# A change to a kernel

A Trainium2 kernel in raw Bass. Each change is traced through the code before it is run; then its result is given, and at the end why.

## The inputs

The reference program's inputs, by name, type and shape:

~~~text
x: float32 [4, 512, 256]
cond_64: float32 [4, 64]
fside_16xSxS_0: float32 [16, 512, 512]
mask_BxS_bk0: bool [4, 512]
L0_cond_wt: float32 [8, 256]
L0_cond_wg: float32 [8, 64]
L0_cond_w_gate: float32 [8, 256, 128]
L0_cond_w_up: float32 [8, 256, 128]
L0_cond_w_down: float32 [8, 128, 256]
L0_cond_sw_gate: float32 [256, 256]
L0_cond_sw_up: float32 [256, 256]
L0_cond_sw_down: float32 [256, 256]
L1_cond_g_in: float32 [256]
L1_cond_null_attn_bias: float32 [16]
L1_cond_Wq: float32 [256, 1024]
L1_cond_Wkv: float32 [256, 128]
L1_cond_Wo: float32 [1024, 256]
L1_cond_g_out: float32 [256]
~~~

## The kernel

This version passes the check below. Parts that the changes do not touch are left out, as marked.

~~~python
from contextlib import ExitStack
import concourse.bass as bass
from concourse import mybir
P = 128
F32 = mybir.dt.float32
F32R = mybir.dt.float32r
BF16 = mybir.dt.bfloat16
U8 = mybir.dt.uint8
I32 = mybir.dt.int32
ALU = mybir.AluOpType
ACT = mybir.ActivationFunctionType
AX_X = mybir.AxisListType.X
AX_XY = mybir.AxisListType.XY
BIG = 1e30
EPS = 1e-5
LEAK = 0.01
CREDIT = 2
def moe_then_attention(nc, x, cond, fside, mask, wt, wg, w_gate, w_up, w_down, sw_gate, sw_up, sw_down,
                       g_in, null_bias, w_q, w_kv, w_o, g_out, out):
    NB, S, H = x.shape
    E = w_gate.shape[0]
    M = w_gate.shape[2]
    NSH = sw_gate.shape[1] // M
    NU = NSH + E
    G = cond.shape[1]
    NH = fside.shape[0]
    INNER = w_q.shape[1]
    DH = INNER // NH
# ... lines 29 to 40 stand in the diff
        def sem(name):
            return ctx.enter_context(nc.semaphore(name))
# ... lines 43 to 48 stand in the diff
        xtl = sb("xtl", [P, KB, NB * S], F32R)
        wraw = sb("wraw", [P, NU * 3 * 256])
        wqh = sb("wqh", [P, KB, INNER], F32R)
        wql = sb("wql", [P, KB, INNER], F32R)
        wkvh = sb("wkvh", [P, KB, 3 * DH], F32R)
# ... lines 54 to 58 left out
        obuf = sb("obuf", [P, QT, H])
        ident = sb("ident", [P, P])
        identb = sb("identb", [P, P], BF16)
        small = hid[0:8, 1, :]
        wtT = sb("wtT", [P, KB, 8])
# ... lines 64 to 69 stand in the diff
        nbias = sb("nbias", [P, NH])
        gin = sb("gin", [P, KB])
        gout = sb("gout", [P, H])
        oc = sb("oc", [P, H])
        masku = obuf[0:1, 2:4, :].rearrange("p t h -> p (t h)").bitcast(U8)
        maskb = sb("maskb", [1, NB * S], BF16)
        onesb = sb("onesb", [1, P], BF16)
        live4 = sb("live4", [1, QT])
        pow2 = sb("pow2", [1, QT])
        livew = sb("livew", [1, 1])
        livei = sb("livei", [1, 1], I32)
# ... lines 81 to 84 left out
        w3 = sb("w3", [P, NT, 3, E], BF16)
        w3t = sb("w3t", [3 * E, NT * P], BF16)
# ... lines 87 to 97 left out
        with ExitStack() as early:
            wh = early.enter_context(nc.sbuf_tensor("wh", [P, NU, 3, 256], F32R))
            wl = early.enter_context(nc.sbuf_tensor("wl", [P, NU, 3, 256], F32R))
        qt_sb = sb("qt_sb", [P, PAIRS, NB, P])
# ... lines 102 to 107 left out
        yt = xtf[:, 0, :, :]
        xn = xtf[:, 1, :, :].rearrange("p k (t h) -> p (k t) h", h=H)
        wraw_u = wraw[:, :].rearrange("p (u w n) -> p u w n", u=NU, w=3)
# ... lines 111 to 121 stand in the diff
        wq_in = sem("wq_in")
        wo_in = sem("wo_in")
        vec_in = sem("vec_in")
        mask_in = sem("mask_in")
# ... lines 126 to 129 left out
        xt_tr = sem("xt_tr")
        xt_ev = sem("xt_ev")
        xt_high = sem("xt_high")
        xt_low = sem("xt_low")
        routed = sem("routed")
        dve_chain = sem("dve_chain")
        pool_chain = sem("pool_chain")
        w3_ready = sem("w3_ready")
        w3_tr = sem("w3_tr")
        w3_ev = sem("w3_ev")
        wh_done = sem("wh_done")
        wl_done = sem("wl_done")
        wqh_done = sem("wqh_done")
        wql_done = sem("wql_done")
        live_done = sem("live_done")
        g_ready = sem("g_ready")
        g_free = sem("g_free")
        u_ready = sem("u_ready")
        u_free = sem("u_free")
        wb_ready = sem("wb_ready")
        wb_free = sem("wb_free")
# ... lines 151 to 153 left out
        down_done = sem("down_done")
        y_free = sem("y_free")
        m_ready = sem("m_ready")
        m_free = sem("m_free")
# ... lines 158 to 168 left out
        xnl_done = sem("xnl_done")
        ob_ready = sem("ob_ready")
        ob_out = sem("ob_out")
        tiles_set = sem("tiles_set")
        q_ready = sem("q_ready")
        q_evac = sem("q_evac")
# ... lines 175 to 182 left out
        v_evac = sem("v_evac")
        s_ready = sem("s_ready")
        s_added = sem("s_added")
# ... lines 186 to 209 left out
        row_out = sem("row_out")
# ... lines 211 to 216 stand in the diff
                  ob_out)
        def wait_apart(eng, semaphore, value):
            eng.wait_ge(semaphore, value)
            eng.sem_inc(passed, 1)
        def split3(mm, acc, wa, wb_, ra, rb, first, last):
            mm(acc, wa, ra, start=first, stop=False)
            mm(acc, wa, rb, start=False, stop=False)
            return mm(acc, wb_, ra, start=False, stop=last)
        @block.sync
# ... lines 226 to 247 stand in the diff
            sp.dma_start(wq_raw, w_q.rearrange("(k p) n -> p k n", p=P)).then_inc(wq_in, 16)
            kvr = w_kv.rearrange("(k p) n -> p k n", p=P)
# ... lines 250 to 280 stand in the diff
                n[0] += 1
                ins.then_inc(pool_chain, 1)
                pool.wait_ge(pool_chain, n[0])
# ... lines 284 to 308 left out
            def after(b):
                wait_apart(pool, mv_done, (b + 1) * QT)
                pool.tensor_scalar(rstd[:, :], mv[:, :, 1], EPS, None, ALU.add).then_inc(ln_eps, 1)
                pool.wait_ge(ln_eps, b + 1)
                pool.tensor_tensor(rstd[:, :], rstd[:, :], half[:, :], ALU.pow).then_inc(rstd_done, 1)
                pool.wait_ge(oc_done, 1)
# ... lines 315 to 348 stand in the diff
                            for b in range(NB):
# ... lines 350 to 362 left out
                    for b in range(NB):
                        wait_apart(pool, ln_mv, t * NB + b + 1)
                        pool.tensor_scalar(rstd[:, b:b + 1], mv[:, b, 1:2], EPS, None, ALU.add).then_inc(ln_eps, 1)
# ... lines 366 to 372 stand in the diff
            act.dma_start(small[:, H:H + G], wg).then_inc(small_in, 16)
            act.dma_start(small[0:NB, H + P:H + P + G], cond).then_inc(small_in, 16)
            act.dma_start(small[0:NB, H + P + G:H + P + 2 * G], cond).then_inc(small_in, 16)
# ... lines 376 to 380 left out
            act.dma_start(nv1[:, 0:DH], cond[1].partition_broadcast(P)).then_inc(vec_in, 16)
            act.sem_inc(g_free, CREDIT)
            act.sem_inc(y_free, CREDIT)
# ... lines 384 to 403 stand in the diff
                act.wait_ge(down_done, n + 1)
                act.activation(huh[:, s % 2, :], hid[:, s % 2, :], ACT.Copy).then_inc(huh_done, 1)
            def xn_evac(b, k):
# ... lines 407 to 449 stand in the diff
                            act.wait_ge(tiles_set, 2)
                            act.activation(kz[0:DH, :, 0, :], proj_ps[0][0:DH, :].rearrange("p (b t) -> p b t", b=NB),
                                           ACT.Copy).then_inc(kv_evac, 1)
# ... lines 453 to 477 left out
                    for b in range(NB):
                        for i in range(2):
                            act.wait_ge(ot_ready, t * (2 * NB) + 2 * b + i + 1)
# ... lines 481 to 487 stand in the diff
            def link(ins):
                chain[0] += 1
                ins.then_inc(dve_chain, 1)
                dve.wait_ge(dve_chain, chain[0])
# ... lines 492 to 500 left out
            link(dve.tensor_copy(nvc[:, :], condT[:, 1:2].to_broadcast([P, P])))
            link(dve.memset(nkz[:, :], 0.0))
# ... lines 503 to 523 stand in the diff
            dve.wait_ge(consts, 3)
# ... lines 525 to 540 left out
            link(dve.tensor_copy(w3[:, :, 0, :], e_[:, :, :]))
            link(dve.tensor_tensor(c_[:, :, :], e_[:, :, :], w3[:, :, 0, :], ALU.subtract))
# ... lines 543 to 559 stand in the diff
                    .then_inc(hul_done, 1)
# ... lines 561 to 573 left out
            def add_moe(b, i):
                dve.wait_ge(m_ready, b * 4 + 1 + i)
                rows = xtok[:, bass.ds(b * QT + 2 * i, 2), :]
                dve.tensor_tensor(rows, rows, misc_ps[:, :].rearrange("p (t h) -> p t h", t=2), ALU.add)\
                    .then_inc(m_free, 1)
            def stats(b):
                wait_apart(dve, m_free, OC_M + b * 4 + 2)
                for t in range(QT):
                    dve.bn_stats(st6[:, t, :], xtok[:, bass.ds(b * QT + t, 1), :]
                                 .rearrange("p a h -> p (a h)")).then_inc(st_done, 1)
                wait_apart(dve, st_done, (b + 1) * QT)
                for t in range(QT):
                    dve.bn_aggr(mv[:, t, :], st6[:, t, :]).then_inc(mv_done, 1)
            def normalise(b):
                dve.wait_ge(rstd_done, b + 1)
                for t in range(QT):
                    dve.tensor_scalar(xn[:, t, :], xtok[:, bass.ds(b * QT + t, 1), :].rearrange("p a h -> p (a h)"),
                                      mv[:, t, 0:1], rstd[:, t:t + 1], ALU.subtract, ALU.mult).then_inc(xn_done, 1)
            def split_xn(b, k):
                dve.wait_ge(m_free, OC_M + b * 4 + 3 + k)
                dst = xth[:, k, bass.ds(b * S, S)]
                dve.tensor_copy(dst, yt[:, k, :]).then_inc(xnh_done, 1)
                dve.wait_ge(xnh_done, b * 2 + k + 1)
                dve.tensor_tensor(xtl[:, k, bass.ds(b * S, S)], yt[:, k, :], dst.bitcast(F32), ALU.subtract)\
                    .then_inc(xnl_done, 1)
            def experts(b, first):
                for s in range(NU):
# ... lines 601 to 606 stand in the diff
                    dve.wait_ge(leaked, n + 1)
                    if s >= NSH:
                        r = b * E + s - NSH
                        dve.wait_ge(wb_ready, r + 1)
                        dve.tensor_tensor(hid[:, s % 2, :], hid[:, s % 2, :], wb_ps[:, :], ALU.mult)\
                            .then_inc(wb_free, 1)
                        dve.wait_ge(wb_free, r + 2)
# ... lines 614 to 619 stand in the diff
                        if s in (2, 3):
                            add_moe(b - 1, s - 2)
                        if s == 4:
                            stats(b - 1)
                        if s == 5:
# ... lines 625 to 653 stand in the diff
                                for g in range(NG):
                                    dve.wait_ge(pv_ready, j * NW + b * NG + g + 1)
# ... lines 656 to 662 left out
                            for b in range(NB):
                                for g in range(NG):
                                    dve.wait_ge(s_ready, j * NW + b * NG + g + 1)
                                    if g == 0:
                                        if b >= 2:
                                            dve.wait_ge(pt_ready, 1 + j * NW + (b - 1) * NG)
                                        else:
                                            dve.wait_ge(pt_ready, 1 + j * NW)
# ... lines 671 to 677 stand in the diff
                                dve.wait_ge(s_max, j * NB + b + 1)
# ... lines 679 to 709 left out
                    for b in range(NB):
                        n = t * NB + b
                        acc = pv_ps[b % 2][:, 0:H]
# ... lines 713 to 715 left out
                        dve.bn_aggr(mv[:, b, :], st6[:, b, :]).then_inc(ln_mv, 1)
# ... lines 717 to 731 stand in the diff
            tr = nc.tensor.transpose
            pe.sem_inc(down_done, CREDIT)
            pe.wait_ge(consts, 2)
            pe.wait_ge(small_in, 64)
            for k in range(KB):
# ... lines 737 to 770 stand in the diff
                if s == 0:
                    pe.wait_ge(y_free, CREDIT + b * KB)
                for k in range(KB):
                    cols = slice(k * P, (k + 1) * P)
                    ins = split3(mm, y_ps[k][:, :], wh[:, s, 2, cols], wl[:, s, 2, cols],
                                 huh[:, s % 2, :], hul[:, s % 2, :], s == 0, s == NU - 1)
                ins.then_inc(down_done, 1)
# ... lines 778 to 783 left out
            def moe_rows(b, i):
                pe.wait_ge(y_free, CREDIT + (b + 1) * KB)
                pe.wait_ge(m_free, OC_M + b * 4 + i)
                for t in range(2):
                    for k in range(KB):
                        ins = tr(misc_ps[:, t * H + k * P:t * H + (k + 1) * P],
                                 yt[:, k, (2 * i + t) * P:(2 * i + t + 1) * P], ident[:, :])
                ins.then_inc(m_ready, 1)
            def xn_cols(b, k):
                pe.wait_ge(xn_done, (b + 1) * QT)
                pe.wait_ge(m_free, OC_M + b * 4 + 2 + k)
                for t in range(QT):
                    ins = tr(misc_ps[:, t * P:(t + 1) * P], xn[:, t, k * P:(k + 1) * P], ident[:, :])
                ins.then_inc(m_ready, 1)
            def experts(b, first):
                for s in range(NU):
                    n = b * NU + s
                    def product(acc, kind):
                        for k in range(KB):
                            cols = slice(k * M, (k + 1) * M)
                            ins = split3(mm, acc, wh[:, s, kind, cols], wl[:, s, kind, cols],
# ... lines 805 to 811 stand in the diff
                        wait_apart(pe, wb_free, b * E + s - NSH + 1)
                        mm(wb_ps[:, :], sel[:, s - NSH, :], w3t[:, bass.ds(b * S, S)], start=True, stop=True)\
                            .then_inc(wb_ready, 1)
                    pe.wait_ge(u_free, n + 1)
# ... lines 816 to 821 stand in the diff
                        if s in (2, 3):
# ... lines 823 to 870 stand in the diff
                                          lambda kk: wkvl[:, kk, 0:2 * DH], k)
                            ins.then_inc(kv_ready, 1)
                            wait_apart(pe, kv_evac, j * 3 + 3)
                            for b in range(NB):
                                ins = tr(proj_ps[0][:, b * DH:(b + 1) * DH], vt[:, b, :], ident[0:DH, 0:DH])
# ... lines 876 to 883 stand in the diff
                                for i in range(2):
                                    ins = mm(acc[:, i * 2 * P:(i + 1) * 2 * P], qt_sb[:, 2 * g + i, b, :],
# ... lines 886 to 904 left out
                            def weighted(b):
# ... lines 906 to 909 left out
                                values(b, NG - 1)
                            pe.wait_ge(ln_norm, 1 + t * NB)
# ... lines 912 to 919 stand in the diff
                            pe.reg_add(jobs, jobs, 1)
                    j = pe.snap(jobs, min_val=0, max_val=QT * QT)
# ... lines 922 to 933 left out
                    def out_project(b):
                        n = t * NB + b
                        pe.wait_ge(ot_evac, 2 * (n + 1))
                        if b >= 2:
                            pe.wait_ge(ln_norm, 1 + n - 1)
                        for jj in range(PAIRS):
# ... lines 940 to 950 stand in the diff
# ... lines 951 to 966 left out
~~~

## The check

Each version is built for the chip and then run in the instruction-level simulator with its race detector on. The run must end, and the outputs must be finite and agree with the reference within bounds. A version can fail by a data race, a semaphore race, a deadlock, NaN or inf, wrong values, a read of memory that it has not written, or a refusal by the build. The simulator fills memory that was never written with NaN and refuses most reads of bytes that still belong to an earlier tile.

## Change 1, to the kernel above

~~~diff
--- before.py
+++ after.py
@@ -29,12 +29,13 @@
     KB = H // P
     QT = S // P
     NT = NB * QT
+    NC = QT
     PAIRS = NH // 2
     HG = 4
     NG = NH // HG
     D1 = DH + 1
     NW = NB * NG
-    assert M == P and S == 512 and KB == 2 and DH == 64 and NB == 4 and NSH == 2 and NU % 2 == 0 and G == DH
+    assert M == P and S == 512 and KB == 2 and DH == 64 and NB == QT == 4 and NSH == 2 and NU % 2 == 0 and G == DH
     with ExitStack() as ctx:
         def sb(name, shape, dt=F32):
             return ctx.enter_context(nc.sbuf_tensor(name, shape, dt))
@@ -43,6 +44,7 @@
         bank = [ctx.enter_context(nc.psum_tensor(f"bank{i}", [P, 512], F32)) for i in range(8)]
         gate_ps, up_ps, wb_ps, y_ps, misc_ps = bank[0:2], bank[2:4], bank[4], bank[5:7], bank[7]
         logit_ps, pt_ps, pv_ps, proj_ps = bank[0:2], bank[2:4], bank[5:7], (bank[4], bank[7])
+        s_ps = (*logit_ps, *proj_ps)
         xtok = sb("xtok", [P, NT, H])
         xtf = sb("xtf", [P, 2, KB, S])
         xth = sb("xth", [P, KB, NB * S], F32R)
@@ -64,6 +66,7 @@
         wgT = sb("wgT", [G, 8])
         condT = sb("condT", [P, 4])
         gcol = hid[0:G, 0, :].rearrange("p (b t) -> p b t", b=NB)
+        glog = sb("glog", [P, NB, E])
         nkz = sb("nkz", [P, 2])
         nvc = sb("nvc", [P, P])
         nv1 = sb("nv1", [P, D1])
@@ -111,11 +114,9 @@
         bias = wraw[:, 0:NH * P].rearrange("p (h k) -> p h k", h=NH)
         wq_raw = wraw[:, NH * P:NH * P + KB * INNER].rearrange("p (k n) -> p k n", k=KB)
         wkv_raw = wraw[:, NH * P + KB * INNER:NH * P + KB * INNER + KB * 3 * DH].rearrange("p (k n) -> p k n", k=KB)
-        xth_q = xth[:, :, :].rearrange("p k (b s) -> p k b s", b=NB)
-        xtl_q = xtl[:, :, :].rearrange("p k (b s) -> p k b s", b=NB)
-        xtok_q = xtok[:, :, :].rearrange("p (b t) h -> p b t h", b=NB)
         mask_q = maskb[:, :].rearrange("o (b s) -> o b s", b=NB)
-        out_q = out.rearrange("b (t p) h -> b p t h", p=P)
+        out_t = out.rearrange("b (t p) h -> t p b h", p=P)
+        x_t = x.rearrange("b (t p) h -> t p b h", p=P)
         x_in = [sem(f"x_in{b}") for b in range(NB)]
         small_in = sem("small_in")
         w_in = [sem(f"w_in{i}") for i in range(1 + E // 2)]
@@ -211,6 +212,10 @@
         passed = sem("passed")
         block = ctx.enter_context(nc.Block())
         UNIT_IN = [0] * NSH + [1 + e // 2 for e in range(E)]
+        def tile_of(c):
+            return (c + QT - 1) & (QT - 1)
+        def chunk_of(tile):
+            return (tile + 1) & (QT - 1)
         OC_M = 2
         TOT = NB * NU
         primed = (s_added, pt_ready, wo_ready, alpha_done, o_added, on_done, ln_norm, v_evac, pt_evac, row_out,
@@ -226,22 +231,19 @@
         def _(sp):
             for semaphore in primed:
                 sp.sem_inc(semaphore, 1)
-            sp.dma_start(xtok[:, 0:QT, :], x[0].rearrange("(t p) h -> p t h", p=P)).then_inc(x_in[0], 16)
+            for c in range(NC):
+                sp.dma_start(xtok[:, c * NB:(c + 1) * NB, :], x_t[tile_of(c)]).then_inc(x_in[c], 16)
             for kind, src in ((0, sw_gate), (1, sw_up)):
                 for u in range(NSH):
                     sp.dma_start(wraw_u[:, u, kind, :].rearrange("p (k m) -> p k m", k=KB),
                                  src.rearrange("(k p) (u m) -> u p k m", p=P, u=NSH)[u]).then_inc(w_in[0], 16)
             sp.dma_start(wraw_u[:, 0:NSH, 2, :], sw_down.rearrange("(u p) h -> p u h", p=P)).then_inc(w_in[0], 16)
-            sp.dma_start(xtok[:, QT:2 * QT, :], x[1].rearrange("(t p) h -> p t h", p=P)).then_inc(x_in[1], 16)
             for i in range(E // 2):
                 for e in (2 * i, 2 * i + 1):
                     for kind, src in ((0, w_gate), (1, w_up)):
                         sp.dma_start(wraw_u[:, NSH + e, kind, :].rearrange("p (k m) -> p k m", k=KB),
                                      src[e].rearrange("(k p) m -> p k m", p=P)).then_inc(w_in[1 + i], 16)
                     sp.dma_start(wraw_u[:, NSH + e, 2, :], w_down[e]).then_inc(w_in[1 + i], 16)
-                if i < 2:
-                    sp.dma_start(xtok[:, (2 + i) * QT:(3 + i) * QT, :],
-                                 x[2 + i].rearrange("(t p) h -> p t h", p=P)).then_inc(x_in[2 + i], 16)
             sp.dma_start(wo[:, :, :], w_o.rearrange("(j p) h -> p j h", p=P)).then_inc(wo_in, 16)
             sp.wait_ge(wh_done, NU)
             sp.wait_ge(wl_done, NU)
@@ -250,31 +252,28 @@
             sp.dma_start(wkv_raw[:, :, 0:DH], kvr[:, :, DH:2 * DH]).then_inc(wq_in, 16)
             sp.dma_start(wkv_raw[:, :, DH:2 * DH], kvr[:, :, 0:DH]).then_inc(wq_in, 16)
             sp.dma_start(wkv_raw[:, :, 2 * DH:3 * DH], kvr[:, :, 0:DH]).then_inc(wq_in, 16)
-            with sp.Fori(0, NB) as b:
-                sp.wait_ge(ob_ready, b + 1)
-                sp.dma_start(out_q[b], obuf[:, :, :]).then_inc(ob_out, 16)
-            sp.wait_ge(ob_out, 1 + 16 * NB)
             sp.wait_ge(live_done, 1)
             live = sp.value_load(livei[0:1, 0:1], min_val=0, max_val=2 ** QT - 1)
             jobs = sp.alloc_register("sp_jobs")
-            tiles = sp.alloc_register("sp_tiles")
             sp.reg_mov(jobs, 0)
-            sp.reg_mov(tiles, 0)
-            with sp.Fori(0, QT) as q:
+            with sp.Fori(0, QT) as t:
+                q = (QT - 1) - t
                 with sp.If((live & ((2 << q) - 1)) > 0):
-                    with sp.Fori(0, q + 1) as k:
+                    with sp.Fori(0, q + 1) as back:
+                        k = (q - back).with_bounds(min_val=0, max_val=QT - 1)
                         with sp.If(((live >> k) & 1) > 0):
                             j = sp.snap(jobs, min_val=0, max_val=QT * QT)
                             sp.wait_ge(s_added, 1 + j * NW)
                             sp.dma_start(bias, fside[:, bass.ds(q * P, P), bass.ds(k * P, P)]
                                          .rearrange("h p k -> p h k")).then_inc(bias_in, 16)
                             sp.reg_add(jobs, jobs, 1)
-                    t = sp.snap(tiles, min_val=0, max_val=QT)
+                    sp.wait_ge(ob_out, 1 + 16 * NC)
                     for b in range(NB):
                         sp.wait_ge(row_done, t * NB + b + 1)
-                        sp.dma_start(out_q[b][:, bass.ds(q, 1), :], obuf[:, b:b + 1, :]).then_inc(row_out, 16)
+                        sp.dma_start(out_t[bass.ds(q, 1), :, b, :].rearrange("a p h -> p a h"),
+                                     obuf[:, b:b + 1, :]).then_inc(row_out, 16)
                     wait_apart(sp, row_out, 1 + t * (16 * NB) + 16 * NB)
-                    sp.reg_add(tiles, tiles, 1)
+            sp.wait_ge(ob_out, 1 + 16 * NC)
         @block.gpsimd
         def _(pool):
             def link(ins, n=[0]):
@@ -315,34 +314,33 @@
                 pool.wait_ge(ob_out, 1 + b * 16)
                 pool.tensor_tensor(obuf[:, :, :], xtok[:, bass.ds(b * QT, QT), :],
                                    oc[:, :].unsqueeze(1).to_broadcast([P, QT, H]), ALU.add).then_inc(ob_ready, 1)
-            with pool.Fori(0, NB) as b:
-                after(b)
             pool.wait_ge(wqh_done, 2)
             pool.tensor_tensor(wql[:, :, :], wq_raw, wqh[:, :, :].bitcast(F32), ALU.subtract).then_inc(wql_done, 1)
             pool.tensor_tensor(wkvl[:, :, :], wkv_raw, wkvh[:, :, :].bitcast(F32), ALU.subtract).then_inc(wql_done, 1)
+            with pool.Fori(0, NC) as c:
+                after(c)
             pool.wait_ge(down_done, CREDIT + TOT)
             pool.memset(kz[:, :, :, :], 0.0).then_inc(tiles_set, 1)
             pool.memset(v1[:, :, DH:D1], 1.0).then_inc(tiles_set, 1)
             pool.wait_ge(live_done, 1)
             live = pool.value_load(livei[0:1, 0:1], min_val=0, max_val=2 ** QT - 1)
             jobs = pool.alloc_register("pool_jobs")
-            tiles = pool.alloc_register("pool_tiles")
             pool.reg_mov(jobs, 0)
-            pool.reg_mov(tiles, 0)
-            with pool.Fori(0, QT) as q:
+            with pool.Fori(0, QT) as t:
+                q = (QT - 1) - t
                 with pool.If((live & ((2 << q) - 1)) > 0):
-                    t = pool.snap(tiles, min_val=0, max_val=QT)
                     wait_apart(pool, on_done, 1 + t * NB)
                     for b in range(NB):
                         ins = pool.tensor_copy(ost[:, b, :, :], nv1[:, :].unsqueeze(1).to_broadcast([P, NH, D1]))
                     ins.then_inc(o_init, 1)
-                    with pool.Fori(0, q + 1) as k:
+                    with pool.Fori(0, q + 1) as back:
+                        k = (q - back).with_bounds(min_val=0, max_val=QT - 1)
                         with pool.If(((live >> k) & 1) > 0):
                             j = pool.snap(jobs, min_val=0, max_val=QT * QT)
                             wait_apart(pool, bias_in, j * 16 + 16)
-                            with pool.If(k < q):
+                            with pool.If(back > 0):
                                 pool.memset(nop1[:, :], 0.0).then_inc(bias_masked, 1)
-                            with pool.If(k >= q):
+                            with pool.If(back < 1):
                                 pool.affine_select(out=bias, in_=bias, compare_op=ALU.is_ge, fill=-BIG, base=0,
                                                    pattern=[[0, NH], [-1, P]], channel_multiplier=1)\
                                     .then_inc(bias_masked, 1)
@@ -366,7 +364,6 @@
                         pool.wait_ge(ln_eps, NB + t * NB + b + 1)
                         pool.tensor_tensor(rstd[:, b:b + 1], rstd[:, b:b + 1], half[:, 0:1], ALU.pow)\
                             .then_inc(ln_rstd, 1)
-                    pool.reg_add(tiles, tiles, 1)
         @block.scalar
         def _(act):
             act.dma_start(small[:, 0:H], wt).then_inc(small_in, 16)
@@ -384,20 +381,16 @@
             def weight_high(u):
                 act.wait_ge(w_in[UNIT_IN[u]], 16 * (5 if u < NSH else 6))
                 act.activation(wh[:, u, :, :], wraw_u[:, u, :, :], ACT.Copy).then_inc(wh_done, 1)
-            for b in range(NB):
+            for c in range(NC):
                 for k in range(KB):
-                    act.wait_ge(xt_tr, KB * b + k + 1)
-                    if b >= 2 and k == 0:
-                        act.wait_ge(routed, b - 1)
-                        act.wait_ge(xt_low, b - 1)
-                    act.activation(xtf[:, b % 2, k, :], bank[2 * (b % 2) + k][:, :], ACT.Copy).then_inc(xt_ev, 1)
-                if b == 0:
-                    weight_high(0)
-                    weight_high(1)
+                    act.wait_ge(xt_tr, KB * c + k + 1)
+                    if c >= 2 and k == 0:
+                        act.wait_ge(routed, c - 1)
+                        act.wait_ge(xt_low, c - 1)
+                    act.activation(xtf[:, c % 2, k, :], bank[2 * (c % 2) + k][:, :], ACT.Copy).then_inc(xt_ev, 1)
+                weight_high(c)
             act.wait_ge(dve_chain, CENTRED)
             act.activation(rt[1][:, :, :], rt[1][:, :, :], ACT.Exp, scale=0.5).then_inc(routed, 1)
-            for u in range(NSH, NU):
-                weight_high(u)
             def unit_high(b, s):
                 n = b * NU + s
                 act.wait_ge(u_free, n + 1 + CREDIT)
@@ -407,43 +400,62 @@
                 act.wait_ge(m_ready, b * 4 + 3 + k)
                 act.activation(yt[:, k, :], misc_ps[:, :], ACT.Copy, scale=gin[:, k:k + 1]).then_inc(m_free, 1)
             act.wait_ge(vec_in, 64)
-            act.wait_ge(xt_low, NB)
+            act.wait_ge(xt_low, NC)
+            def sum_evac(b):
+                act.wait_ge(down_done, CREDIT + (b + 1) * NU)
+                act.wait_ge(xnl_done, b * 2)
+                for k in range(KB):
+                    act.activation(yt[:, k, :], y_ps[k][:, :], ACT.Copy).then_inc(y_free, 1)
+            def store(b):
+                act.wait_ge(ob_ready, b + 1)
+                act.dma_start(out_t[bass.ds(tile_of(b), 1)].rearrange("a p b h -> p (a b) h"), obuf[:, :, :]).then_inc(ob_out, 16)
             def experts(b, first):
                 for s in range(NU):
                     if s >= 1:
                         unit_high(b, s - 1)
+                    elif not first:
+                        unit_high(b - 1, NU - 1)
                     act.wait_ge(g_ready, b * NU + s + 1)
                     act.wait_ge(hul_done, b * NU + s + 1)
                     act.activation(hid[:, s % 2, :], gate_ps[s % 2][:, :], ACT.Copy).then_inc(g_free, 1)
-                    if s in (6, 7) and not first:
-                        xn_evac(b - 1, s - 6)
-                unit_high(b, NU - 1)
-                act.wait_ge(down_done, CREDIT + (b + 1) * NU)
-                act.wait_ge(xnl_done, b * 2)
-                for k in range(KB):
-                    act.activation(yt[:, k, :], y_ps[k][:, :], ACT.Copy).then_inc(y_free, 1)
+                    if first and s + NC < NU:
+                        weight_high(s + NC)
+                    if first and s == NU - 1:
+                        act.wait_ge(wq_in, 64)
+                        act.activation(wqh[:, :, :], wq_raw, ACT.Copy).then_inc(wqh_done, 1)
+                        act.activation(wkvh[:, :, :], wkv_raw, ACT.Copy).then_inc(wqh_done, 1)
+                    if not first:
+                        if s == 0:
+                            sum_evac(b - 1)
+                        if s in (6, 7):
+                            xn_evac(b - 1, s - 6)
+                        if s == 8:
+                            store(b - 1)
             experts(0, True)
-            with act.Fori(1, NB) as b:
+            with act.Fori(1, NC) as b:
                 experts(b, False)
+            unit_high(NC - 1, NU - 1)
+            sum_evac(NC - 1)
+            def q_evacuate(t):
+                for j in range(PAIRS):
+                    act.wait_ge(q_ready, t * PAIRS + j + 1)
+                    act.activation(qt_sb[:, j, :, :].rearrange("p b t -> p (b t)"), logit_ps[j % 2][:, :], ACT.Copy,
+                                   scale=float(DH) ** -0.5).then_inc(q_evac, 1)
+            q_evacuate(0)
             for k in range(KB):
-                xn_evac(NB - 1, k)
-            act.wait_ge(wq_in, 64)
-            act.activation(wqh[:, :, :], wq_raw, ACT.Copy).then_inc(wqh_done, 1)
-            act.activation(wkvh[:, :, :], wkv_raw, ACT.Copy).then_inc(wqh_done, 1)
+                xn_evac(NC - 1, k)
+            store(NC - 1)
             act.wait_ge(live_done, 1)
             live = act.value_load(livei[0:1, 0:1], min_val=0, max_val=2 ** QT - 1)
             jobs = act.alloc_register("act_jobs")
-            tiles = act.alloc_register("act_tiles")
             act.reg_mov(jobs, 0)
-            act.reg_mov(tiles, 0)
-            with act.Fori(0, QT) as q:
+            with act.Fori(0, QT) as t:
+                q = (QT - 1) - t
                 with act.If((live & ((2 << q) - 1)) > 0):
-                    t = act.snap(tiles, min_val=0, max_val=QT)
-                    for j in range(PAIRS):
-                        act.wait_ge(q_ready, t * PAIRS + j + 1)
-                        act.activation(qt_sb[:, j, :, :].rearrange("p b t -> p (b t)"), proj_ps[j % 2][:, :], ACT.Copy,
-                                       scale=float(DH) ** -0.5).then_inc(q_evac, 1)
-                    with act.Fori(0, q + 1) as k:
+                    with act.If(t > 0):
+                        q_evacuate(t)
+                    with act.Fori(0, q + 1) as back:
+                        k = (q - back).with_bounds(min_val=0, max_val=QT - 1)
                         with act.If(((live >> k) & 1) > 0):
                             j = act.snap(jobs, min_val=0, max_val=QT * QT)
                             act.wait_ge(kv_ready, j + 1)
@@ -481,7 +493,6 @@
                             act.activation(ssb[:, 1, 8 * (b % 2) + 4 * i:8 * (b % 2) + 4 * i + 4, :]
                                            .rearrange("p h t -> p (h t)"), pt_ps[i][:, :], ACT.Copy)\
                                 .then_inc(ot_evac, 1)
-                    act.reg_add(tiles, tiles, 1)
         @block.vector
         def _(dve):
             chain = [0]
@@ -503,21 +514,25 @@
             link(dve.tensor_copy(nkz[0:DH, 0:1], condT[0:DH, 0:1]))
             link(dve.tensor_copy(nkz[DH:P, 1:2], condT[DH:P, 0:1]))
             dve.memset(nv1[:, DH:D1], 1.0).then_inc(small_ev, 1)
-            for b in range(NB):
-                cols = slice(b * S, (b + 1) * S)
-                dve.wait_ge(xt_ev, KB * (b + 1))
-                dve.tensor_copy(xth[:, :, cols], xtf[:, b % 2, :, :]).then_inc(xt_high, 1)
-                dve.wait_ge(xt_high, b + 1)
-                dve.tensor_tensor(xtl[:, :, cols], xtf[:, b % 2, :, :], xth[:, :, cols].bitcast(F32),
+            for c in range(NC):
+                cols = slice(c * S, (c + 1) * S)
+                dve.wait_ge(xt_ev, KB * (c + 1))
+                dve.tensor_copy(xth[:, :, cols], xtf[:, c % 2, :, :]).then_inc(xt_high, 1)
+                dve.wait_ge(xt_high, c + 1)
+                dve.tensor_tensor(xtl[:, :, cols], xtf[:, c % 2, :, :], xth[:, :, cols].bitcast(F32),
                                   ALU.subtract).then_inc(xt_low, 1)
             full = [P, NT, E]
             e_, c_, k_, o_ = rt
-            dve.wait_ge(routed, NB)
-            link(dve.tensor_copy(c_[:, :, :].rearrange("p t e -> p (t e)"), wb_ps[:, 0:NT * E]))
+            dve.wait_ge(routed, NC)
+            link(dve.tensor_copy(glog[:, :, :].rearrange("p b e -> p (b e)"), wb_ps[:, NT * E:(NT + NB) * E]))
+            link(dve.tensor_tensor(c_[:, :, :].rearrange("p (c b) e -> p c (b e)", b=NB),
+                                   wb_ps[:, 0:NT * E].rearrange("p (c n) -> p c n", c=NC),
+                                   glog[:, :, :].rearrange("p b e -> p (b e)").unsqueeze(1)
+                                   .to_broadcast([P, NC, NB * E]), ALU.add))
             link(dve.reduce_max(r1[0][:, :, 0], c_[:, :, :], AX_X))
             link(dve.tensor_tensor(c_[:, :, :], c_[:, :, :], r1[0][:, :, :].to_broadcast(full), ALU.subtract))
             assert chain[0] == CENTRED, chain[0]
-            dve.wait_ge(routed, NB + 1)
+            dve.wait_ge(routed, NC + 1)
             link(dve.reduce_sum(r1[0][:, :, 0], c_[:, :, :], AX_X))
             link(dve.reciprocal(r1[0][:, :, :], r1[0][:, :, :]))
             link(dve.tensor_tensor(e_[:, :, :], c_[:, :, :], r1[0][:, :, :].to_broadcast(full), ALU.mult))
@@ -543,17 +558,19 @@
             link(dve.tensor_copy(w3[:, :, 1, :], c_[:, :, :]))
             link(dve.tensor_tensor(e_[:, :, :], c_[:, :, :], w3[:, :, 1, :], ALU.subtract))
             dve.tensor_copy(w3[:, :, 2, :], e_[:, :, :]).then_inc(w3_ready, 1)
-            dve.wait_ge(w3_tr, 1)
-            dve.tensor_copy(w3t[:, 0:NT * P // 2], wb_ps[0:3 * E, :].bitcast(BF16)).then_inc(w3_ev, 1)
-            dve.wait_ge(w3_tr, 2)
-            dve.tensor_copy(w3t[:, NT * P // 2:NT * P], misc_ps[0:3 * E, :].bitcast(BF16)).then_inc(m_free, 1)
-            dve.wait_ge(mask_in, 16)
-            link(dve.tensor_scalar(maskb[:, :], masku[:, :], -1.0, BIG, ALU.add, ALU.mult))
-            link(dve.tensor_reduce(live4[:, :], masku[:, :].rearrange("o (b k s) -> o k b s", b=NB, k=QT),
-                                   AX_XY, ALU.max))
-            link(dve.tensor_tensor(live4[:, :], live4[:, :], pow2[:, :], ALU.mult))
-            link(dve.reduce_sum(livew[:, :], live4[:, :], AX_X))
-            dve.tensor_copy(livei[:, :], livew[:, :]).then_inc(live_done, 1)
+            def weights_kept():
+                dve.wait_ge(w3_tr, 1)
+                dve.tensor_copy(w3t[:, 0:NT * P // 2], wb_ps[0:3 * E, :].bitcast(BF16)).then_inc(w3_ev, 1)
+                dve.wait_ge(w3_tr, 2)
+                dve.tensor_copy(w3t[:, NT * P // 2:NT * P], misc_ps[0:3 * E, :].bitcast(BF16)).then_inc(m_free, 1)
+            def mask_and_live():
+                dve.wait_ge(mask_in, 16)
+                link(dve.tensor_scalar(maskb[:, :], masku[:, :], -1.0, BIG, ALU.add, ALU.mult))
+                link(dve.tensor_reduce(live4[:, :], masku[:, :].rearrange("o (b k s) -> o k b s", b=NB, k=QT),
+                                       AX_XY, ALU.max))
+                link(dve.tensor_tensor(live4[:, :], live4[:, :], pow2[:, :], ALU.mult))
+                link(dve.reduce_sum(livew[:, :], live4[:, :], AX_X))
+                dve.tensor_copy(livei[:, :], livew[:, :]).then_inc(live_done, 1)
             def unit_low(b, s):
                 dve.wait_ge(huh_done, b * NU + s + 1)
                 dve.tensor_tensor(hul[:, s % 2, :], hid[:, s % 2, :], huh[:, s % 2, :].bitcast(F32), ALU.subtract)\
@@ -601,6 +618,10 @@
                     n = b * NU + s
                     if s >= 1:
                         unit_low(b, s - 1)
+                    elif not first:
+                        unit_low(b - 1, NU - 1)
+                    if first and s == NSH:
+                        weights_kept()
                     dve.wait_ge(g_free, n + 1 + CREDIT)
                     dve.scalar_tensor_tensor(out=hid[:, s % 2, :], in0=hid[:, s % 2, :], scalar=LEAK,
                                              in1=hid[:, s % 2, :], op0=ALU.mult, op1=ALU.max).then_inc(leaked, 1)
@@ -614,6 +635,8 @@
                     dve.wait_ge(u_ready, n + 1)
                     dve.tensor_tensor(hid[:, s % 2, :], hid[:, s % 2, :], up_ps[s % 2][:, :], ALU.mult)\
                         .then_inc(u_free, 1)
+                    if first and s == NU // 2:
+                        mask_and_live()
                     if first and s == NU - 1:
                         null_row()
                     if not first:
@@ -625,29 +648,27 @@
                             normalise(b - 1)
                         if s in (6, 7):
                             split_xn(b - 1, s - 6)
-                unit_low(b, NU - 1)
             experts(0, True)
-            with dve.Fori(1, NB) as b:
+            with dve.Fori(1, NC) as b:
                 experts(b, False)
+            unit_low(NC - 1, NU - 1)
             for i in range(2):
-                add_moe(NB - 1, i)
-            stats(NB - 1)
-            normalise(NB - 1)
+                add_moe(NC - 1, i)
+            stats(NC - 1)
+            normalise(NC - 1)
             for k in range(KB):
-                split_xn(NB - 1, k)
-            dve.wait_ge(ob_out, 1 + 16 * NB)
+                split_xn(NC - 1, k)
             live = dve.value_load(livei[0:1, 0:1], min_val=0, max_val=2 ** QT - 1)
             jobs = dve.alloc_register("dve_jobs")
-            tiles = dve.alloc_register("dve_tiles")
             dve.reg_mov(jobs, 0)
-            dve.reg_mov(tiles, 0)
-            with dve.Fori(0, QT) as q:
+            with dve.Fori(0, QT) as t:
+                q = (QT - 1) - t
                 with dve.If((live & ((2 << q) - 1)) > 0):
-                    t = dve.snap(tiles, min_val=0, max_val=QT)
                     dve.wait_ge(null_ready, t + 1)
                     dve.tensor_tensor(mstate[:, :, :], proj_ps[0][:, 0:NB * NH].rearrange("p (b h) -> p b h", b=NB),
                                       nbias[:, :].unsqueeze(1).to_broadcast([P, NB, NH]), ALU.add).then_inc(m_init, 1)
-                    with dve.Fori(0, q + 1) as k:
+                    with dve.Fori(0, q + 1) as back:
+                        k = (q - back).with_bounds(min_val=0, max_val=QT - 1)
                         with dve.If(((live >> k) & 1) > 0):
                             j = dve.snap(jobs, min_val=0, max_val=QT * QT)
                             def gather(b):
@@ -671,7 +692,7 @@
                                             dve.wait_ge(wo_ready, 1 + t * NB)
                                     hs = slice(g * HG, (g + 1) * HG)
                                     dve.tensor_tensor(ssb[:, b % 2, hs, :],
-                                                      logit_ps[g % 2][:, :].rearrange("p (h k) -> p h k", h=HG),
+                                                      s_ps[g][:, :].rearrange("p (h k) -> p h k", h=HG),
                                                       bias[:, hs, :], ALU.add).then_inc(s_added, 1)
                                 dve.wait_ge(s_added, 1 + j * NW + (b + 1) * NG)
                                 dve.reduce_max(mx[:, :], ssb[:, b % 2, :, :], AX_X).then_inc(s_max, 1)
@@ -717,15 +738,15 @@
                         dve.wait_ge(ln_rstd, n + 1)
                         if b == 0:
                             dve.wait_ge(row_out, 1 + t * (16 * NB))
+                            dve.wait_ge(ob_out, 1 + 16 * NC)
                         dve.tensor_scalar(obuf[:, b, :], acc, mv[:, b, 0:1], rstd[:, b:b + 1],
                                           ALU.subtract, ALU.mult).then_inc(ln_norm, 1)
                         dve.wait_ge(ln_norm, 1 + n + 1)
                         dve.tensor_tensor(obuf[:, b, :], obuf[:, b, :], gout[:, :], ALU.mult).then_inc(ln_scale, 1)
                         dve.wait_ge(ln_scale, n + 1)
                         dve.tensor_tensor(obuf[:, b, :], obuf[:, b, :],
-                                          xtok[:, bass.ds(b * QT + q, 1), :].rearrange("p a h -> p (a h)"),
+                                          xtok[:, bass.ds(chunk_of(q) * NB + b, 1), :].rearrange("p a h -> p (a h)"),
                                           ALU.add).then_inc(row_done, 1)
-                    dve.reg_add(tiles, tiles, 1)
         @block.tensor
         def _(pe):
             mm = nc.tensor.matmul
@@ -737,34 +758,37 @@
                 tr(misc_ps[:, 8 * k:8 * k + 8], small[:, k * P:(k + 1) * P], ident[0:8, 0:8])
             tr(misc_ps[0:G, 16:24], small[:, H:H + G], ident[0:8, 0:8])
             tr(misc_ps[:, 24:28], small[0:NB, H + P:H + 2 * P], ident[0:NB, 0:NB]).then_inc(small_tr, 1)
-            for b in range(NB):
-                pe.wait_ge(x_in[b], 16)
+            for c in range(NC):
+                pe.wait_ge(x_in[c], 16)
                 for k in range(KB):
-                    if b >= 2:
-                        pe.wait_ge(xt_ev, KB * (b - 2) + k + 1)
-                    for t in range(QT):
-                        ins = tr(bank[2 * (b % 2) + k][:, t * P:(t + 1) * P],
-                                 xtok[:, b * QT + t, k * P:(k + 1) * P], ident[:, :])
+                    if c >= 2:
+                        pe.wait_ge(xt_ev, KB * (c - 2) + k + 1)
+                    for b in range(NB):
+                        ins = tr(bank[2 * (c % 2) + k][:, b * P:(b + 1) * P],
+                                 xtok[:, c * NB + b, k * P:(k + 1) * P], ident[:, :])
                     ins.then_inc(xt_tr, 1)
-                if b == 0:
+                if c == 0:
                     pe.wait_ge(small_ev, 1)
-                pe.wait_ge(xt_ev, KB * (b + 1))
-                for t in range(QT):
-                    acc = wb_ps[:, (b * QT + t) * E:(b * QT + t + 1) * E]
+                    for b in range(NB):
+                        mm(wb_ps[:, (NT + b) * E:(NT + b + 1) * E], gcol[:, b, :], wgT[:, :], start=True, stop=True)
+                pe.wait_ge(xt_ev, KB * (c + 1))
+                for b in range(NB):
+                    acc = wb_ps[:, (c * NB + b) * E:(c * NB + b + 1) * E]
                     for k in range(KB):
-                        mm(acc, xtf[:, b % 2, k, t * P:(t + 1) * P], wtT[:, k, :], start=(k == 0), stop=False)
-                    ins = mm(acc, gcol[:, b, :], wgT[:, :], start=False, stop=True)
+                        ins = mm(acc, xtf[:, c % 2, k, b * P:(b + 1) * P], wtT[:, k, :],
+                                 start=(k == 0), stop=(k == KB - 1))
                 ins.then_inc(routed, 1)
-            pe.wait_ge(w3_ready, 1)
-            for i, dst in enumerate((wb_ps, misc_ps)):
-                view = dst[0:3 * E, :].bitcast(BF16)
-                for t in range(NT // 2):
-                    ins = tr(view[:, t * P:(t + 1) * P],
-                             w3[:, i * NT // 2 + t, :, :].rearrange("p k e -> p (k e)"), identb[:, :])
-                ins.then_inc(w3_tr, 1)
-            pe.wait_ge(w3_ev, 1)
-            pe.wait_ge(m_free, 1)
-            pe.wait_ge(xt_low, NB)
+            pe.wait_ge(xt_low, NC)
+            def weights_transposed():
+                pe.wait_ge(w3_ready, 1)
+                for i, dst in enumerate((wb_ps, misc_ps)):
+                    view = dst[0:3 * E, :].bitcast(BF16)
+                    for n in range(NT // 2):
+                        ins = tr(view[:, n * P:(n + 1) * P],
+                                 w3[:, i * NT // 2 + n, :, :].rearrange("p k e -> p (k e)"), identb[:, :])
+                    ins.then_inc(w3_tr, 1)
+                pe.wait_ge(w3_ev, 1)
+                pe.wait_ge(m_free, 1)
             def down(b, s):
                 n = b * NU + s
                 pe.wait_ge(hul_done, n + 1 + CREDIT)
@@ -805,7 +829,10 @@
                                          xth[:, k, bass.ds(b * S, S)], xtl[:, k, bass.ds(b * S, S)],
                                          k == 0, k == KB - 1)
                         return ins
-                    pe.wait_ge(wl_done, s + 1)
+                    if first:
+                        pe.wait_ge(wl_done, s + 1)
+                        if s == NSH:
+                            weights_transposed()
                     pe.wait_ge(g_free, n + 1)
                     product(gate_ps[s % 2][:, :], 0).then_inc(g_ready, 1)
                     if s >= NSH:
@@ -816,6 +843,8 @@
                     product(up_ps[s % 2][:, :], 1).then_inc(u_ready, 1)
                     if s >= 1:
                         down(b, s - 1)
+                    elif not first:
+                        down(b - 1, NU - 1)
                     if first and s == NU - 1:
                         null_row()
                     if not first:
@@ -823,48 +852,61 @@
                             moe_rows(b - 1, s - 2)
                         if s in (6, 7):
                             xn_cols(b - 1, s - 6)
-                down(b, NU - 1)
             experts(0, True)
-            with pe.Fori(1, NB) as b:
+            with pe.Fori(1, NC) as b:
                 experts(b, False)
+            down(NC - 1, NU - 1)
+            def project(acc, high, low, tile):
+                first_col = chunk_of(tile) * S
+                for k in range(KB):
+                    ins = split3(mm, acc, high(k), low(k), xth[:, k, bass.ds(first_col, S)],
+                                 xtl[:, k, bass.ds(first_col, S)], k == 0, k == KB - 1)
+                return ins
+            def q_project(t, j):
+                if isinstance(t, int) and j < 2:
+                    pe.wait_ge(g_free, TOT + CREDIT)
+                if j >= 2:
+                    pe.wait_ge(q_evac, t * PAIRS + j - 1)
+                project(logit_ps[j % 2][:, :], lambda k: wqh[:, k, j * P:(j + 1) * P],
+                        lambda k: wql[:, k, j * P:(j + 1) * P], (QT - 1) - t).then_inc(q_ready, 1)
+            pe.wait_ge(wql_done, 2)
+            for j in range(PAIRS // 2):
+                q_project(0, j)
             for i in range(2):
-                moe_rows(NB - 1, i)
+                moe_rows(NC - 1, i)
+            for j in range(PAIRS // 2, PAIRS):
+                q_project(0, j)
             for k in range(KB):
-                xn_cols(NB - 1, k)
-            pe.wait_ge(wql_done, 2)
-            pe.wait_ge(xnl_done, 2 * NB)
-            pe.wait_ge(m_free, OC_M + 4 * NB)
-            pe.wait_ge(wb_free, 1 + NB * E)
+                xn_cols(NC - 1, k)
+            pe.wait_ge(m_free, OC_M + 4 * NC)
+            pe.wait_ge(wb_free, 1 + NC * E)
+            pe.wait_ge(u_free, TOT + CREDIT)
             pe.wait_ge(live_done, 1)
             live = pe.value_load(livei[0:1, 0:1], min_val=0, max_val=2 ** QT - 1)
             jobs = pe.alloc_register("pe_jobs")
-            tiles = pe.alloc_register("pe_tiles")
             pe.reg_mov(jobs, 0)
-            pe.reg_mov(tiles, 0)
-            def project(acc, high, low, tile):
-                for k in range(KB):
-                    ins = split3(mm, acc, high(k), low(k), xth_q[:, k, :, bass.ds(tile * P, P)],
-                                 xtl_q[:, k, :, bass.ds(tile * P, P)], k == 0, k == KB - 1)
-                return ins
-            with pe.Fori(0, QT) as q:
+            with pe.Fori(0, QT) as t:
+                q = (QT - 1) - t
                 with pe.If((live & ((2 << q) - 1)) > 0):
-                    t = pe.snap(tiles, min_val=0, max_val=QT)
-                    for j in range(PAIRS):
-                        if j >= 2:
-                            pe.wait_ge(q_evac, t * PAIRS + j - 1)
-                        project(proj_ps[j % 2][:, :], lambda k: wqh[:, k, j * P:(j + 1) * P],
-                                lambda k: wql[:, k, j * P:(j + 1) * P], q).then_inc(q_ready, 1)
+                    with pe.If(t > 0):
+                        j = pe.snap(jobs, min_val=0, max_val=QT * QT)
+                        pe.wait_ge(s_added, 1 + j * NW)
+                        for j in range(PAIRS):
+                            q_project(t, j)
                     pe.wait_ge(q_evac, (t + 1) * PAIRS)
                     for b in range(NB):
                         for j in range(PAIRS):
                             ins = mm(proj_ps[0][:, b * NH + 2 * j:b * NH + 2 * j + 2], qt_sb[:, j, b, :], nkz[:, :],
                                      start=True, stop=True)
                     ins.then_inc(null_ready, 1)
-                    with pe.Fori(0, q + 1) as k:
+                    with pe.Fori(0, q + 1) as back:
+                        k = (q - back).with_bounds(min_val=0, max_val=QT - 1)
                         with pe.If(((live >> k) & 1) > 0):
                             j = pe.snap(jobs, min_val=0, max_val=QT * QT)
                             pe.wait_ge(m_init, t + 1)
                             pe.wait_ge(v_evac, 1 + j)
+                            pe.wait_ge(s_added, 1 + j * NW)
+                            pe.wait_ge(xnl_done, (chunk_of(k) + 1) * KB)
                             project(proj_ps[0][:, :], lambda kk: wkvh[:, kk, DH:3 * DH],
                                     lambda kk: wkvl[:, kk, DH:3 * DH], k)
                             ins = project(proj_ps[1][:, :], lambda kk: wkvh[:, kk, 0:2 * DH],
@@ -876,8 +918,10 @@
                             ins.then_inc(v_ready, 1)
                             def logits(b, g):
                                 w = j * NW + b * NG + g
-                                acc = logit_ps[g % 2]
-                                wait_apart(pe, s_added, 1 + (w - 1 if b * NG + g >= 2 else j * NW))
+                                acc = s_ps[g]
+                                wait_apart(pe, s_added, 1 + (w - NG + 1 if b > 0 else j * NW))
+                                if b == 0 and g == 0:
+                                    pe.wait_ge(v_evac, 1 + j + 1)
                                 mm(acc[:, :].rearrange("p (h k) -> p h k", h=HG), onesb[:, :],
                                    mask_q[:, b:b + 1, bass.ds(k * P, P)].to_broadcast([1, HG, P]),
                                    start=True, stop=False)
@@ -912,8 +956,6 @@
                             for b in range(NB):
                                 for g in range(NG):
                                     logits(b, g)
-                                if b == 0:
-                                    pe.wait_ge(v_evac, 1 + j + 1)
                                 if b >= 1:
                                     weighted(b - 1)
                             weighted(NB - 1)
@@ -940,11 +982,12 @@
                             ins = mm(pv_ps[b % 2][:, 0:H], ssb[:, 1, 8 * (b % 2) + jj, :], wo[:, jj, :],
                                      start=(jj == 0), stop=(jj == PAIRS - 1))
                         ins.then_inc(wo_ready, 1)
-                    for b in range(NB):
+                    out_transposes(0)
+                    for b in range(1, NB):
                         out_transposes(b)
-                        out_project(b)
-                    pe.reg_add(tiles, tiles, 1)
-CENTRED = 14
+                        out_project(b - 1)
+                    out_project(NB - 1)
+CENTRED = 15
 _INS = ["x", "cond_64", "fside_16xSxS_0", "mask_BxS_bk0", "L0_cond_wt", "L0_cond_wg", "L0_cond_w_gate",
         "L0_cond_w_up", "L0_cond_w_down", "L0_cond_sw_gate", "L0_cond_sw_up", "L0_cond_sw_down", "L1_cond_g_in",
         "L1_cond_null_attn_bias", "L1_cond_Wq", "L1_cond_Wkv", "L1_cond_Wo", "L1_cond_g_out"]
~~~

### Trace

1. Hunks in order.
- Sizes: `NC = QT`; the assert adds `NB == QT == 4`.
- `s_ps = (*logit_ps, *proj_ps)` is banks 0, 1, 4, 7. New `glog` is [P,4,8] F32, 128 bytes per partition.
- Views: `out_t`, `x_t` replace the batch views. `tile_of` and `chunk_of` rotate tiles: chunks 0..3 hold tiles 3, 0, 1, 2, all batches.
- SP: loads by chunk, no first-pass stores, descending `q`, `t` as the loop variable, a new `ob_out` wait.
- Pool: `wql`/`wkvl` before `after`; `back` loops.
- ACT: weights spread out, last unit and `sum_evac` moved to the next chunk, stores issued here, early `q_evacuate(0)`.
- DVE: gate part added through `glog`; `weights_kept` at s=2, `mask_and_live` at s=5; `ob_out` wait moved.
- PE: gate product once, transposes of w3 at s=2, deferred `down`, early Q in `logit_ps`, four logit banks, output transposes one step ahead. `CENTRED` is 15.

2. Layout. `xtok` row c*4+b holds batch b of tile `tile_of(c)`, and xth columns c*512+b*128 follow it. `w3t` columns `bass.ds(b * S, S)` use the same order with b as chunk. `chunk_of(3)=0`, `chunk_of(2)=3`, `chunk_of(0)=1` invert `tile_of`. The projected 512 columns are (b t), which is what `qt_sb` and `kz` expect. The final residual `chunk_of(q) * NB + b` names the right row.

3. Routing. The gate products write `wb_ps` columns 128..159; token groups write 0..127. `start=True` clears bits of the bank, not data, as the Trainium skill's PSUM page says, and each two-matmul group closes before the next starts. The `tensor_tensor` has one PSUM input and one from `glog`. One linked operation was added: 14 becomes 15. `gcol` is read only at c=0, after `small_ev`. Closed.

4. Does the x pipeline keep its reuse? At c=2, ACT waits `routed` 1 and `xt_low` 1, so chunk 0's `xtf[:, 0]` is consumed. PE waits `xt_ev` 1 and 2 before banks 0 and 1. `weight_high(0..3)` needs `w_in[0]` 80 and `w_in[1]` 96, which SP feeds without waiting. In expert chunk 0, s=0..5 adds units 4..9: ten `wh_done`, as SP's `wait_ge(wh_done, NU)` needs.

5. Can the late w3 work block? At s=2 PE has finished up(1) and down(0), then waits `w3_ready` and `w3_ev`. DVE reaches `weights_kept` after up(1) and `unit_low(0,1)`; the latter needs ACT `unit_high(0,1)`, met by `u_free` and the down credit of 2. No cycle. `wb_ps` is first used for expert weights after `w3_ev`. Experts can now overlap routing; hid slot 0 is written after PE's `gcol` reads. The lines that place `rt` and `r1` are left out, so overlap with hid cannot be checked.

6. Deferred down, chunk 1, s=0: ACT does `unit_high(0,9)`, evacuates gate(1,0), then `sum_evac(0)` waits `down_done` 12. PE does gate, up, then `down(0,9)`, which needs `hul_done` 12 from DVE's `unit_low(0,9)` at its s=0 start. DVE needs only ACT's first step. PE's `down(1,0)` at s=1 waits `y_free` 4, given by `sum_evac(0)`. For chunk 3 the same holds, with `xnl_done` 4 for `sum_evac(2)` set in chunk 2. NU is even, so slots alternate across chunks. Closed.

7. Early Wq. At chunk 0, s=9, ACT waits `wq_in` 64; SP loads after ten `wh_done` and ten `wl_done`, both needed by PE's s=9 gate anyway. Pool then subtracts and enters `after(0)`, whose `mv_done` comes in chunk 1. `bias` is wraw floats 0..2047 and `wq_raw` starts at 2048, so SP's earlier bias load touches neither Wq nor unfinished raw weights.

8. obuf. `masku` sits there until `mask_and_live` in chunk 0; Pool's first obuf write follows chunk 0's `mv_done`, issued by DVE later. `after(c)` waits `ob_out` 1+16c; ACT stores c at s=8 of chunk c+1, after Pool's `ob_ready`. `after(3)` needs store(2), ahead of ACT's tail. In `store`, `p (a b) h` groups a dimension of size one; no element is misaddressed by it. Final rows wait `ob_out` 65 on DVE and on SP, so obuf reuse and the DRAM overwrite are ordered.

9. Is `qt_sb`, placed over the early weights, written too soon? `q_project(0)` follows `down(3,9)` on PE, and the skill's TensorE page says MATMULs start and complete in program order. `q_ready` therefore covers the last weight read. Banks 0 and 1 wait `g_free` TOT+CREDIT. Tile 3 is chunk 0: its split at chunk 1 precedes DVE increments that PE waits for in chunks 2 and 3, so the removed full `xnl_done` wait is covered.

10. Tail cycle? ACT: `sum_evac(3)`, eight Q evacuations, `xn_evac(3)`. PE: Q0..3, moe rows, Q4..7, xn columns. `moe_rows` needs `sum_evac` and DVE's adds; neither waits on a Q evacuation still behind it. No cycle. For t=1, tile 2 is chunk 3: even with k=2 dead, `s_added >= 1+j*NW` follows DVE's last split, because a nonzero `live` gives at least one job at t=0. Taken tiles form a prefix of t, so replacing `tiles` by `t` keeps the counts.

11. `livei` on DVE is loaded without its own `live_done` wait. DVE is a strict FIFO, and `rstd_done` and `xnh_done` waits depend on DVE instructions finishing far later than the copy. Closed.

12. Four logit banks. For b=1, g=0, job 0: w=4, wait 1+1, the consumption of w=0 in bank 0. For b=3, g=3: w=15, wait 13, w=11 consumed. For b=0 all of the prior job is consumed. Banks 4 and 7 hold K/V first: `kv_evac` 3j+3 frees bank 7 and `v_evac` j+2 frees bank 4 before logits(0,0). The next K/V projection waits `s_added` 1+j*16; null logits at t>0 follow the same wait, and `m_init` guards their read. The instructions that raise `v_evac` are left out, so whether they precede the softmax cannot be read.

13. Output order is T0, T1, P0, T2, P1, T3, P2, P3. `ssb[:, 1, 0:8]` is refilled for b=2 only after `ot_ready` of T2, behind P0. P(b) waits `ot_evac` 2(n+1). T1 now follows T0 without P0's wait between, so `pt_ps` reuse rests on waits inside `out_transposes`, which is left out. `pv_ps` reuse still waits `ln_norm`.

14. Pool's `back > 0` equals k<q and `back < 1` the diagonal, one `bias_masked` per job either way. Descending k leaves the running softmax valid. The added 128 bytes are small.

15. Weighing: no printed line gives a fault. The riskiest new access is a logits write into banks 4 and 7, closed by the early `v_evac` wait and `w - NG + 1`. The residual risk is the unseen body of `out_transposes` and the unseen placement of the routing temporaries. The forecast is a pass.

Verdict before the run: it passes the check (chance of passing: 73 in 100).

### Result

The version passed the check.

## Why change 1 passed

A near version deadlocked:

~~~text
DeadlockException: Deadlock detected!
simulate(): machine quiescent with 17 timeline(s) still parked — deadlock:
  core 0 I-1508: parked on SemWait { wait: SyncWait { sync_type: semaphore, id: 144, ant_name: Some("m_ready"), wait_mode: sem_ge_imm, wait_value: Some(13), wait_reg: None }, receive_overhead_ns: 7 }
  core 0 I-2604: parked on SemWait { wait: SyncWait { sync_type: semaphore, id: 131, ant_name: Some("wql_done"), wait_mode: sem_ge_imm, wait_value: Some(2), wait_reg: None }, receive_overhead_ns: 12 }
[cut]
~~~

From that version to this one:

~~~diff
--- before.py
+++ after.py
@@ -315,9 +315,9 @@
                 pool.tensor_tensor(obuf[:, :, :], xtok[:, bass.ds(b * QT, QT), :],
                                    oc[:, :].unsqueeze(1).to_broadcast([P, QT, H]), ALU.add).then_inc(ob_ready, 1)
-            with pool.Fori(0, NC) as c:
-                after(c)
             pool.wait_ge(wqh_done, 2)
             pool.tensor_tensor(wql[:, :, :], wq_raw, wqh[:, :, :].bitcast(F32), ALU.subtract).then_inc(wql_done, 1)
             pool.tensor_tensor(wkvl[:, :, :], wkv_raw, wkvh[:, :, :].bitcast(F32), ALU.subtract).then_inc(wql_done, 1)
+            with pool.Fori(0, NC) as c:
+                after(c)
             pool.wait_ge(down_done, CREDIT + TOT)
             pool.memset(kz[:, :, :, :], 0.0).then_inc(tiles_set, 1)
~~~

The riskiest place is the chain from Pool to the early query projection. PE now has `pe.wait_ge(wql_done, 2)` before `q_project(0, j)`, which stands before `moe_rows(NC - 1, i)`. Pool makes `wql` and `wkvl` after `pool.wait_ge(wqh_done, 2)`, and now does so ahead of its `after(c)` loop. ACT raises `wqh_done` in expert chunk 0, so Pool finishes both subtractions without any of the last chunk's results.

The near version ran the loop first. Its `after(3)` waits `mv_done` 16, which DVE raises in `stats(3)`, behind `add_moe(3, 0)` with its `m_ready` wait of 3*4+1 = 13. PE makes that thirteenth increment in `moe_rows(3, 0)`, behind the `wql_done` wait, and Pool raises `wql_done` only after `after(3)`. The message shows the two waits: I-1508 on `m_ready` 13, likely DVE's, and I-2604 on `wql_done` 2, likely PE's. Pool's own parked wait is cut.

In the earlier kernel the loop also came first, but PE waited on `wql_done` after `moe_rows` and `xn_cols`, so the circle was open. The rule comes from the code: a producer must not queue behind work that needs what its consumer does only after its wait on that producer.

On a chip. No chip run of this version is shown, and a pass in the simulator leaves that open.

The trace in hindsight. The forecast was right. Step 7 holds the deciding order, "Pool then subtracts and enters `after(0)`", but does not tie it to PE's new wait on `wql_done`. Step 10 asks about a tail cycle and lists ACT, PE and DVE; its "No cycle" holds, yet it leaves out PE's `wql_done` wait and Pool's `after(3)`, the edge that deadlocks in the near version. The closing step ranks the logits banks instead. Steps 5, 12 and 13 rest partly on left-out lines: the routing temporaries, the evacuation of bank 7 and `v_evac`, and `out_transposes`. The pass settles those doubts for the simulator run only.

To carry over. When a consumer's wait moves ahead of work that feeds another engine's loop, check whether the producer of that semaphore is queued behind that same loop, and follow the circle through every engine, Pool included.
